# A change to a kernel

A Trainium2 kernel in raw Bass. Each change is traced through the code before it is run; then its result is given, and at the end why.

## The inputs

From the reference program:

~~~python
kernel_name = 'mk_adaln_ffn_d4_seqx_r8_746b77'
~~~

The reference program's inputs, by name, type and shape:

~~~text
x: float32 [64, 32, 512]
itok_B_8_3872: int32 [64]
itok_B_1_14: int32 [64]
itok_B_0_7: int32 [64]
itok_B_9_3973: int32 [64]
L0_cond_log_dt: float32 [32]
L0_cond_C: float32 [32, 64, 2]
L0_cond_log_A_real: float32 [32, 64]
L0_cond_A_imag: float32 [32, 64]
L0_cond_D: float32 [32]
L0_ffn_weight_fp8: float8_e4m3fn [512, 512]
L0_ffn_weight_scale: float32 [1]
L1_cond_weight: float32 [16, 512, 512]
L1_ffn_w1: float32 [1376, 512]
L1_ffn_w2: float32 [1376, 512]
L1_ffn_w3: float32 [512, 1376]
L2_cond_W: float32 [512, 512]
L2_cond_Wr: float32 [8, 512]
L2_cond_A: float32 [8, 16, 512]
L2_cond_B: float32 [8, 512, 16]
L2_ffn_Wq: float32 [64, 512]
L2_ffn_Wr: float32 [48, 64]
L2_ffn_aux_keys: float32 [128, 64]
L2_ffn_aux_values: float32 [128, 512]
L2_ffn_Wvd: float32 [32, 512]
L2_ffn_Wvu: float32 [512, 32]
L2_ffn_Wu1: float32 [128, 512]
L2_ffn_bu1: float32 [128]
L2_ffn_Wu2: float32 [1, 128]
L2_ffn_bu2: float32 [1]
L2_ffn_gate_w1: float32 []
L2_ffn_gate_bias: float32 []
L2_ffn_log_rel: float32 [128]
L3_cond_conv_w: float32 [1, 1, 5]
L3_ffn_W: float32 [512, 512]
L3_ffn_b: float32 [512]
L3_ffn_A: float32 [512, 32]
L3_ffn_Bmat: float32 [32, 512]
L3_ffn_LiMEs: float32 [8, 32]
~~~

## The kernel

This version passes the check below. Parts that the changes do not touch are left out, as marked.

~~~python
import numpy as np
import concourse.bass as bass
from concourse import mybir
from contextlib import ExitStack
f32 = mybir.dt.float32
f16 = mybir.dt.float16
bf16 = mybir.dt.bfloat16
i32 = mybir.dt.int32
u8 = mybir.dt.uint8
u16 = mybir.dt.uint16
ALU = mybir.AluOpType
ACT = mybir.ActivationFunctionType
AX = mybir.AxisListType
P = 128
NB, S, D = 64, 32, 512
TOK = NB * S
DC = D // P
TB = 4
TW = TOK // TB
NT = TW // P
TT = TOK // P
MODES = 64
LA, LC = 16, 32
PAD = P
KROW = PAD + D
GH = 2
HG = S // GH
ADAPT = 16
GB = 4
GX = 4
NGR = (NB + ADAPT * (GB - 1)) // GB
HID = 1376
HCH = [min(P, HID - P * c) for c in range((HID + P - 1) // P)]
NH = len(HCH)
E, R = 8, 16
BOT, RDIM, NSLOT, VB = 64, 48, 128, 32
RANK = 32
BLK = 64
HALF = 1408
SENT = 6
CMULT = LC + LA
ANCH = TOK // 2
# ... lines 43 to 46 left out
BOUNDS = ((NF4[:-1] + NF4[1:]) * np.float32(0.5)).astype(np.float32)
STEPS = (NF4[1:] - NF4[:-1]).astype(np.float32)
STEEP = 2.0 ** 40
ROUND = float(1.5 * 2 ** 23)
# ... lines 51 to 53 left out
TWO_PI = 2 * np.pi
PI_A = float(np.float32(6.28125))
PI_B = float(np.float32(np.round((TWO_PI - 6.28125) * 2 ** 21) / 2 ** 21))
PI_C = float(np.float32(TWO_PI - 6.28125 - PI_B))
C_ID = 0
C_MUL = C_ID + P
C_IOTA = C_MUL + CMULT
C_L = C_IOTA + P
C_PCOL = C_L + DC
C_BND = C_PCOL + 1
C_COLS = C_BND + len(BOUNDS)
def constants():
    c = np.zeros((P, C_COLS), np.float32)
    c[:, C_ID:C_ID + P] = np.eye(P)
    c[:, C_MUL:C_MUL + CMULT] = np.concatenate([np.arange(LC), LC * np.arange(LA)])
    c[:, C_IOTA:C_IOTA + P] = np.arange(P)
    p = np.arange(P)[:, None]
    c[:, C_L:C_L + DC] = np.arange(DC) * P + p
    c[:, C_PCOL] = np.arange(P)
    c[:, C_BND:] = -BOUNDS * np.float32(STEEP)
    diag = (np.arange(NB)[:, None] == (np.arange(TOK) // S)[None, :]).astype(np.float32)
    return c, diag
def build(nc, A, out):
    ctx = ExitStack()
    with ctx:
        def sb(name, shape, dt=f32):
            return ctx.enter_context(nc.sbuf_tensor(name, shape, dt))
        ps = ctx.enter_context(nc.psum_tensor("ps", [P, 8, 512], f32))
        kpad = nc.dram_tensor("kpad", [S, KROW], f32, kind="Internal")
        xkeep = nc.dram_tensor("xkeep", [P, DC, TOK], f32, kind="Internal")
        X = sb("X", [P, DC, TOK])
# ... lines 85 to 87 left out
        Y = yf.rearrange("p (c n) -> p c n", c=DC)
        uf = Up[:, :, :].rearrange("p c n -> p (c n)")
        uc = uf[:, 0:DC * TOK].rearrange("p (c n) -> p c n", c=DC)
        T = sb("T", [P, 2, GH, D])
# ... lines 92 to 96 left out
        def chunk(wf, c):
            return wf[:, c * DC * P:c * DC * P + DC * HCH[c]].rearrange("p (k h) -> p k h", k=DC)
# ... lines 99 to 108 left out
        NTR = LC + 2 * LA
        trig = w1f[:, 0:S * NTR].rearrange("p (h m) -> p h m", h=S)
        dec = w1f[:, S * NTR:S * (NTR + CMULT)].rearrange("p (h m) -> p h m", h=S)
        whole = w2f[:, 0:S * NTR].rearrange("p (h m) -> p h m", h=S)
        n0 = S * NTR
        pc = w2f[:, n0:n0 + S * LA].rearrange("p (h m) -> p h m", h=S)
        pq = w2f[:, n0 + S * LA:n0 + 2 * S * LA].rearrange("p (h m) -> p h m", h=S)
        n0 += 2 * S * LA
        HQ = S // 4
        ksb = w2f[:, n0:n0 + HQ * LC].rearrange("p (h m) -> p h m", h=HQ)
        kdk = w2f[:, n0 + HQ * LC:n0 + 2 * HQ * LC].rearrange("p (h m) -> p h m", h=HQ)
        n0 += 2 * HQ * LC
        sm = w2f[:, n0:n0 + 32 * S].rearrange("p (k h) -> p k h", h=S)
        zpad = w3f[0:S, 5120:5120 + PAD]
        strips = [T[:, i, :, :] for i in range(2)] + [
            w3f[:, 2048 + i * GH * D:2048 + (i + 1) * GH * D].rearrange("p (k l) -> p k l", k=GH) for i in range(3)]
        NS = len(strips)
        w0u = w1f[:, 4992:5504].bitcast(u8).rearrange("p (c o) -> p c o", c=DC)
        w0 = w3f[:, 0:2048].rearrange("p (c o) -> p c o", c=DC)
        h16a = acc[:, 0:1024].bitcast(u16).rearrange("p (c o) -> p c o", c=DC)
        h16b = raw[:, 1, 0:1024].bitcast(u16).rearrange("p (c o) -> p c o", c=DC)
# ... lines 130 to 145 left out
        NWS, WSINC = 3, [16, 32, 16]
        WS = [[w3f[:, o + c * D:o + (c + 1) * D] for c in range(k)] for o, k in ((DC * D, DC), (2 * DC * D, DC - 1), (0, DC))]
        WS[1].append(w1f[:, (NH - 3) * DC * P:(NH - 2) * DC * P])
        NG = 4
# ... lines 150 to 184 left out
        UPS = [(tb, c) for pair in range(0, TB, 2) for c in range(NH) for tb in (pair, pair + 1)]
        DOWNS = [(tb, c) for tb in range(TB) for c in range(NH)]
        in_u = [Up[:, i % DC, i // DC * TW:(i // DC + 1) * TW] for i in range(2 * DC)]
        RING = len(in_y) + len(in_x) + len(in_t) + len(in_u)
        T_FIRST = RING - len(in_t)
        slots, kept_x, after = {}, [], {}
# ... lines 191 to 207 left out
        X_FIRST = min(UPS.index(n) for n in kept_x)
        X_LAST = max(DOWNS.index(n) for n in kept_x)
        free = [0]
        def cut(n, parts=P):
            a = free[0]
            free[0] += n
            assert free[0] <= DC * TOK
            return uf[0:parts, a:a + n]
        def tiles(n, k, parts=P):
            return cut(n * k, parts).rearrange("p (t k) -> p t k", t=n)
# ... lines 218 to 232 left out
        PR = w1f[:, 0:TT * NSLOT].rearrange("p (t k) -> p t k", t=TT)
        PT = w1f[:, 2048:4096]
        SL, ZA, YM = 0, RANK, 2 * RANK
# ... lines 236 to 250 left out
        G = yf[:, TOK:2 * TOK]
# ... lines 252 to 257 left out
        lv = sb("lv", [P, TT])
        lvs = sb("lvs", [P, 2])
        lrn = sb("lrn", [P, TT])
        den = sb("den", [P, TT])
        gq = sb("gq", [P, 6, TT])
        s = {}
        for n in """l_zq g_xs d_nrm m_ready m_used g_nrm d_xs p_w16 a_rk a_v2 p_rke a_kk g_pad d_wz p_va a_va p_lgt a_lgt l_l3 a_w16 d_w16 d_ak d_rmx a_fo g_x2 l_cst l_s4 l_s5 l_w0 l_u l_x l_len l_ids l_kpz l_kp0 l_kp1 l_kp2 l_kp3 l_dsk g_dsk d_kz l_keep l_back l_strip0 l_strip1 l_strip2 l_strip3 l_strip4 l_raw0 l_raw1 l_wa0 l_wa1 l_wa2 l_late l_prep l_l3w
                l_sml l_diag l_bm l_out d_sl
                v_step d_ones d_zp0 d_ang a_ang d_pp p_k d_k d_w0 p_conv d_conv p_ffn0 d_x1
                d_oneh p_ord d_ord p_ad ad_out  d_dq p_qt a_qt p_gu a_silu d_h p_down d_x2
                p_prep a_v1 p_v2 p_lg d_gl a_ge d_gate p_ha a_ha p_gx d_hg p_c2 a_c2 g_xc
                p_tr d_st p_q a_q p_gup a_gu p_lr a_lr p_sc d_am a_pr a_lv p_lv a_sg d_un a_gt
                d_pn p_pt a_pt p_aux d_x3 p_za a_zt d_yd d_ys a_yg d_gex p_gb a_g d_zg p_sl d_mx g_mx d_lg3 a_e3 d_th a_mk
                d_w3 p_wt a_wt p_pm d_zp p_o d_o""".split():
            s[n] = ctx.enter_context(nc.semaphore(n))
        block = ctx.enter_context(nc.Block())
        UNITS = [(1, c) for c in range(NH)] + [(3, q) for q in range(4)]
        NU = len(UNITS)
        LEV = len(BOUNDS)
        PARTS = LEV * NU
        NCV, NF0, NAD = 10, 26, 57
        UP_A = 18
        BANKS0 = [4, 5, 0, 1, 2, 3]
        BANKS_AUX = [6, 7, 4, 5]
        BANKS3 = [2, 3, 6, 7, 4, 5, 0, 1]
        QB = np.cumsum([0] + [2 if k == 1 else (NH + 3) // 4 for k, _ in UNITS]).tolist()
        K_CONV = [min(max(g - 4, 0), NCV) for g in range(HG)]
        K_FFN0 = [NCV + min(2 * (n + 1), NF0) for n in range(TB * DC)]
        AD_LAST = K_FFN0[-1] + NAD
        K_AD = [K_FFN0[-1] + (a + 1) * NAD // ADAPT for a in range(ADAPT)]
        W12 = LEV * NH
        K_UP = [AD_LAST - (-(W12 - AD_LAST) * (n + 1) // UP_A) if n < UP_A else
# ... lines 290 to 292 left out
        def normed(eng, u):
            if u == 0:
                eng.wait_ge(s["g_nrm"], 1)
            else:
                eng.wait_ge(s["d_nrm"], u)
        QBANK = [6 + i % 2 if i < QB[2] else 4 + i % 4 for i in range(QB[NU])]
        def free_bank(i):
            return max([j + 1 for j in range(i) if QBANK[j] == QBANK[i]], default=0)
        def parts_of(K, i, first=0):
            return range(K[i - 1] if i else first, K[i])
        def units_between(a, b):
            return [u for u in range(NU) if a < LEV * (u + 1) <= b]
        def turns_ffn0(n):
            return units_between(K_FFN0[n - 3] if n >= 3 else 0, K_FFN0[n - 2]) if n >= 2 else []
        def turns_ad(a):
            if a == 0:
                return []
            return units_between(K_AD[a - 2] if a >= 2 else K_FFN0[-1], K_AD[a - 1]) + (
                units_between(K_AD[a - 1], K_AD[a]) if a == ADAPT - 1 else [])
        def turns_up(n):
            late = [u for u in units_between(AD_LAST, PARTS)]
            at = {u: min(next(i for i in range(RING) if K_UP[i] >= LEV * (u + 1)) + (1 if u == NU - 2 else 2), RING - 1)
                  for u in late}
            return [u for u in late if at[u] == n]
        def unit_shape(u):
            return (HCH[UNITS[u][1]], 2 * D) if UNITS[u][0] == 1 else (P, HALF)
        def acc_of(u):
            return acc if u % 2 == 0 else tf if u >= 3 else acc_early
        def banks_before(u):
            return QB[u - 1] if u >= 2 else 0
# ... lines 323 to 343 left out
        def down_bank(tb):
            return 4 - 4 * (tb % 2)
        def tok(tb):
            return slice(tb * TW, (tb + 1) * TW)
        def tile(tb, t):
            return slice(tb * TW + t * P, tb * TW + (t + 1) * P)
        @block.sync
        def _(sp):
            halves = [slice(half * MODES, (half + 1) * MODES) for half in range(2)]
            sp.dma_start(sm[:, 0, :], A["log_dt"].partition_broadcast(P)).then_inc(s["l_s4"], 16)
            for r in halves:
                sp.dma_start(sm[r, 1, :], A["log_A_real"]).then_inc(s["l_s4"], 16)
                sp.dma_start(sm[r, 2, :], A["A_imag"]).then_inc(s["l_s4"], 16)
            sp.dma_start(cst[:, :], A["const"]).then_inc(s["l_cst"], 16)
            for r in halves:
                sp.dma_start(sm[r, 3, :], A["C_re"]).then_inc(s["l_s5"], 16)
                sp.dma_start(sm[r, 4, :], A["C_im"]).then_inc(s["l_s5"], 16)
            sp.dma_start(leni[:, 0, :], A["len0"].partition_broadcast(P)).then_inc(s["l_len"], 16)
            sp.dma_start(leni[:, 1, :], A["len3"].partition_broadcast(P)).then_inc(s["l_len"], 16)
            sp.dma_start(w0u, A["w0"].bitcast(u8).rearrange("(c p) o -> p c o", p=P)).then_inc(s["l_w0"], 16)
            sp.dma_start(wsc[:, :], A["w0scale"].partition_broadcast(P)).then_inc(s["l_w0"], 16)
            for c in range(DC):
                sp.dma_start(uc[:, c, :], A["xconv"][c]).then_inc(s["l_u"], 16)
            def load_unit(u):
                kind, c = UNITS[u]
                if u >= 2:
                    sp.wait_ge(s["m_ready"], 15 * (u - 1))
                    sp.wait_ge(s[f"l_raw{u % 2}"], 32 * (u // 2))
                slot = raw[:, u % 2, :]
                got = s[f"l_raw{u % 2}"]
                if kind == 1:
                    h = HCH[c]
                    sp.dma_start(slot[0:h, 0:D], A["w1"][c * P:c * P + h, :]).then_inc(got, 16)
                    sp.dma_start(slot[0:h, D:2 * D], A["w2"][c * P:c * P + h, :]).then_inc(got, 16)
                else:
                    g, q = c // 2, c % 2
                    o = q * (2 * HID - HALF)
                    for k in range(2):
                        cols = slice(k * HALF // 2, (k + 1) * HALF // 2)
                        sp.dma_start(slot[:, cols], A["w3"][g * P:(g + 1) * P, o + cols.start:o + cols.stop]
                                     ).then_inc(got, 16)
            load_unit(0)
            sp.dma_start(X[:, :, :], A["xT"].rearrange("(c p) n -> p c n", p=P)).then_inc(s["l_x"], 16)
            kv = kpad.ap()
            sp.wait_ge(s["d_zp0"], 1)
            sp.dma_start(kv[:, 0:PAD], zpad).then_inc(s["l_kpz"], 16)
            sp.wait_ge(s["g_dsk"], 1)
            for q in range(4):
                sp.dma_start(sm[q * 32:q * 32 + 1, 5, 0:HQ], A["Dskip"][q * HQ:(q + 1) * HQ].rearrange("(a h) -> a h", a=1)
                             ).then_inc(s["l_dsk"], 16)
            kr = kv[:, PAD:KROW].rearrange("h (a c) -> a h c", a=LA)
            sp.wait_ge(s["d_k"], 1)
            for q in range(4):
                sp.dma_start(kr[:, q * HQ:(q + 1) * HQ, :], ksb[q * 32:q * 32 + LA, :, :]).then_inc(s[f"l_kp{q}"], 16)
            sp.wait_ge(s["l_kpz"], 16)
            for g in range(HG):
                if g >= NS:
                    sp.wait_ge(s["p_conv"], g - NS + 1)
                    sp.wait_ge(s[f"l_strip{g % NS}"], 16 * (g // NS))
                if g * GH % HQ == 0:
                    sp.wait_ge(s[f"l_kp{g * GH // HQ}"], 16)
                sp.dma_start(strips[g % NS], bass.AP(kpad, g * GH * KROW + 1, [[1, P], [KROW, GH], [1, D]])
                             ).then_inc(s[f"l_strip{g % NS}"], 16)
                if g == NS - 1:
                    sp.wait_ge(s["d_w0"], 1)
                    load_unit(1)
                for u in units_between(K_CONV[g - NS - 1] if g > NS else 0, K_CONV[g - NS]) if g >= NS else []:
                    load_unit(u + 2)
            def keep(tb):
                sp.wait_ge(s["d_x1"], (tb + 1) * DC)
                sp.dma_start(xkeep.ap()[:, :, tok(tb)], X[:, :, tok(tb)]).then_inc(s["l_keep"], 16)
            def load_adapter(a):
                w = a % NWS
                if w == 1:
                    sp.dma_start(w3f[:, 2 * DC * D:2 * DC * D + (DC - 1) * D].rearrange("p (c o) -> p c o", c=DC - 1),
                                 A["wa"][a][0:(DC - 1) * P, :].rearrange("(c p) o -> p c o", p=P)).then_inc(s["l_wa1"], 16)
                    sp.dma_start(WS[1][DC - 1], A["wa"][a][(DC - 1) * P:, :]).then_inc(s["l_wa1"], 16)
                else:
                    o = DC * D if w == 0 else 0
                    sp.dma_start(w3f[:, o:o + DC * D].rearrange("p (c o) -> p c o", c=DC),
                                 A["wa"][a].rearrange("(c p) o -> p c o", p=P)).then_inc(s[f"l_wa{w}"], 16)
            sp.wait_ge(s["p_conv"], HG)
            load_adapter(0)
            load_adapter(1)
# ... lines 428 to 480 left out
        def _(pool):
            nc.gpsimd.memset(sm[:, 5, :], 0.0).then_inc(s["g_dsk"], 1)
            nc.gpsimd.memset(kdk, 0.0).then_inc(s["g_dsk"], 1)
            pool.dma_start(idc_i[:, :], A["ids"].rearrange("(n a) -> n a", a=1)).then_inc(s["l_ids"], 16)
            pool.dma_start(idr_i[:, :], A["ids"].partition_broadcast(NB)).then_inc(s["l_ids"], 16)
            for dst, src in ((l2r[:, :, :], A["wr"].rearrange("(c p) o -> p c o", p=P)), (rq48[:, :], A["wrq"]),
                             (akT[0:BOT, :], A["akT"]),
                             (akT[BOT:BOT + 1, :], A["log_rel"].partition_broadcast(1)),
                             (kk[BOT:BOT + 1, 0:NSLOT], A["log_rel"].partition_broadcast(1)),
                             (bu1[:, :], A["bu1"].rearrange("(n a) -> n a", a=1)), (wu2[:, :], A["wu2"]),
                             (gsc[:, 0:1], A["gate_w1"].partition_broadcast(P)),
                             (gsc[:, 1:2], A["gate_bias"].partition_broadcast(P)),
                             (gsc[:, 2:3], A["bu2"].partition_broadcast(P)),
                             (b3[:, :], A["b3"]), (b8[:, :], A["b3row"][0:E].partition_broadcast(P)),
                             (lim[:, :], A["lim"]), (limT[:, :], A["limT"]),
                             (cw[hi64, :], A["conv_w"].partition_broadcast(NB)),
                             (lc_i[hi64, :], A["len3"].rearrange("(n a) -> n a", a=1))):
                pool.dma_start(dst, src).then_inc(s["l_sml"], 16)
            for q in range(4):
                src = A["lang"][q]
                pool.dma_start(lan_i[q * S:(q + 1) * S, :], src.partition_broadcast(S)).then_inc(s["l_sml"], 16)
            pool.wait_ge(s["l_dsk"], 64)
            pool.wait_ge(s["g_dsk"], 2)
            nc.gpsimd.tensor_copy(kdk[:, :, 0], sm[:, 5, 0:HQ]).then_inc(s["g_dsk"], 1)
            h, w = unit_shape(0)
            pool.wait_ge(s["d_rmx"], 1)
            r = raw[0:h, 0, 0:w].rearrange("p (n k) -> p n k", k=BLK)
            nc.gpsimd.tensor_tensor(r, r, rmax[0:h, 0:w // BLK].unsqueeze(2).to_broadcast([h, w // BLK, BLK]),
                                    ALU.mult).then_inc(s["g_nrm"], 1)
            pool.wait_ge(s["d_ord"], 1)
            first = [pool.value_load(order[0:1, GX + i:GX + i + 1], min_val=0, max_val=NB - 1) for i in range(12)]
            pool.wait_ge(s["d_x1"], TB * DC)
            pool.sem_inc(s["g_xs"], GX - GB + 1)
            for i, b in enumerate(first):
                pool.tensor_copy(Y[:, :, (GX + i) * S:(GX + i + 1) * S], X[:, :, bass.ds(b * S, S)]).then_inc(s["g_xs"], 1)
            with pool.Fori(GX // 4 + 3, NB // 4) as t:
                bs = [pool.value_load(order[0:1, bass.ds(t * 4 + i, 1)], min_val=0, max_val=NB - 1) for i in range(4)]
                for i, b in enumerate(bs):
                    pool.tensor_copy(Y[:, :, bass.ds(t * (4 * S) + i * S, S)], X[:, :, bass.ds(b * S, S)]).then_inc(s["g_xs"], 1)
            nc.gpsimd.memset(Yp[:, DC * TOK:], 0.0).then_inc(s["g_xs"], GB)
            pool.wait_ge(s["l_back"], 16 * TB)
            for tb in range(TB - 2):
                pool.wait_ge(s["a_fo"], tb + 1)
                with pool.Fori(0, TW // S // 4) as t:
                    bs = [pool.value_load(order[0:1, bass.ds(t * 4 + (tb * (TW // S) + i), 1)], min_val=0, max_val=NB - 1)
                          for i in range(4)]
                    for i, b in enumerate(bs):
                        pool.tensor_tensor(X[:, :, bass.ds(b * S, S)], X[:, :, bass.ds(b * S, S)],
                                           fo[tb][:, :, bass.ds(t * (4 * S) + i * S, S)], ALU.add
                                           ).then_inc(s["g_x2"], 1)
            pool.wait_ge(s["p_down"], TB * NH)
            nc.gpsimd.memset(wz[:, :, 2 * E:ZA], 0.0).then_inc(s["g_pad"], 1)
            nc.gpsimd.memset(w3f[0:YM, 0:TOK], 0.0).then_inc(s["g_pad"], 1)
            for tb in range(TB):
                pool.wait_ge(s["a_c2"], tb + 1)
                pool.wait_ge(s["p_c2"], tb + 1)
                nc.gpsimd.tensor_tensor(X[:, :, tok(tb)], X[:, :, tok(tb)], Y[:, :, tok(tb)], ALU.add
                                        ).then_inc(s["g_xc"], 1)
            pool.wait_ge(s["d_mx"], 1)
            nc.gpsimd.partition_all_reduce(gm2, mx2, P, bass.bass_isa.ReduceOp.absmax).then_inc(s["g_mx"], 1)
        NSML = 16 * 20
        @block.scalar
        def _(act):
            act.wait_ge(s["d_ang"], 1)
            nc.scalar.activation(dec, dec, ACT.Exp).then_inc(s["a_ang"], 1)
            turn1 = float(np.float32(2 * 3.1415925))
            nc.scalar.activation(sm[:, 10, :], sm[:, 13, :], ACT.Sin, scale=-turn1).then_inc(s["a_ang"], 1)
            nc.scalar.activation(sm[:, 11, :], sm[:, 8, :], ACT.Sin, scale=turn1).then_inc(s["a_ang"], 1)
            nc.scalar.activation(sm[:, 12, :], sm[:, 8, :], ACT.Sin, scale=turn1 / 2).then_inc(s["a_ang"], 1)
            act.wait_ge(s["d_ang"], 2)
            nc.scalar.activation(trig, whole, ACT.Sin, scale=-turn1).then_inc(s["a_ang"], 1)
            def level(m):
                u, i = divmod(m, LEV)
                h, w = unit_shape(u)
                normed(act, u)
                if m >= 2:
                    act.wait_ge(s["m_used"], m - 1)
                nc.scalar.activation(above[0:h, m % 2, 0:w], raw[0:h, u % 2, 0:w], ACT.Relu,
                                     scale=STEEP, bias=cst[0:h, C_BND + i:C_BND + i + 1]).then_inc(s["m_ready"], 1)
            def evac_quant(u):
                for m, pairs in enumerate(quant_dests(u)):
                    act.wait_ge(s["p_qt"], QB[u] + m + 1)
                    for dst, src in pairs:
                        last = nc.scalar.activation(dst, src, ACT.Copy)
                    last.then_inc(s["a_qt"], 1)
# ... lines 566 to 590 left out
            def layer1_out(tb):
                act.wait_ge(s["p_down"], (tb + 1) * NH)
                b0 = down_bank(tb)
                nc.scalar.activation(fo[tb], ps[:, b0:b0 + 4, :], ACT.Copy).then_inc(s["a_fo"], 1)
# ... lines 595 to 623 left out
            def logits(tb):
                act.wait_ge(s["p_lgt"], tb + 1)
                if tb:
                    act.wait_ge(s["p_lg"], tb)
                nc.scalar.activation(lgT, ps[:, 1, 0:P], ACT.Copy).then_inc(s["a_lgt"], 1)
            def rank_in(tb):
                act.wait_ge(s["p_ha"], tb + 1)
                if tb:
                    act.wait_ge(s["d_hg"], tb)
                nc.scalar.activation(ha, ps[:, 0, :], ACT.Copy).then_inc(s["a_ha"], 1)
                act.wait_ge(s["d_gl"], tb + 1)
                nc.scalar.activation(ge, ge, ACT.Exp).then_inc(s["a_ge"], 1)
# ... lines 636 to 668 left out
            def turned(tb):
                act.wait_ge(s["p_pt"], tb + 1)
                nc.scalar.activation(PT[:, tok(tb)], ps[:, 4 + tb % 2, :], ACT.Copy).then_inc(s["a_pt"], 1)
            def slices(tb):
                act.wait_ge(s["p_za"], tb + 1)
                nc.scalar.activation(zt[:, tok(tb)], ps[0:YM, tb, :], ACT.Copy).then_inc(s["a_zt"], 1)
# ... lines 675 to 687 left out
            act.wait_ge(s["d_th"], 1)
            nc.scalar.activation(mk3, mk3, ACT.Sigmoid, scale=2.0).then_inc(s["a_mk"], 1)
            for k in range(2):
                act.wait_ge(s["p_wt"], k + 1)
                nc.scalar.activation(wT[:, k * 512:(k + 1) * 512], ps[0:E, k, :], ACT.Copy).then_inc(s["a_wt"], 1)
        @block.tensor
        def _(pe):
            def mm(o, l, r, start, stop, **kw):
                return nc.tensor.matmul(o, l, r, start=start, stop=stop, **kw)
            pe.wait_ge(s["d_pp"], 1)
            pe.wait_ge(s["d_kz"], 1)
            for i in range(HQ):
                for q in range(4):
                    h = q * HQ + i
                    last = mm(ps[q * 32:q * 32 + LA, 6, i * LC:(i + 1) * LC], pc[:, h, :], trig[:, h, 0:LC], True, True)
            last.then_inc(s["p_k"], 1)
            pe.wait_ge(s["l_cst"], 16)
            pe.wait_ge(s["d_ones"], 1)
            pe.wait_ge(s["d_oneh"], 1)
            mm(ps[0:1, 5, 0:NB], cst[0:NB, C_PCOL:C_PCOL + 1], oneh[:, 0:NB], True, True)
            mm(ps[0:1, 5, NB:NB + ADAPT + 1], ones[0:NB, 0:1], oneh[:, NB:], True, True).then_inc(s["p_ord"], 1)
            def turn_unit(u):
                kind, c = UNITS[u]
# ... lines 711 to 722 left out
                        groups.append([(ps[0:HCH[i], QBANK[n + m], (i - c0) * P:(i - c0 + 1) * P],
                                        acc[:, o + i * P:o + i * P + HCH[i]], P) for i in range(c0, min(c0 + 4, NH))])
                for m, group in enumerate(groups):
                    if free_bank(n + m):
                        pe.wait_ge(s["a_qt"], free_bank(n + m))
                    elif n + m < 2:
                        pe.wait_ge(s["d_k"], 1)
                    else:
                        pe.wait_ge(s["d_x1"], TB * DC)
                    for dst, src, h in group:
                        last = nc.tensor.transpose(dst, src, ident[0:h, 0:h])
                    last.then_inc(s["p_qt"], 1)
            pe.wait_ge(s["l_u"], 16 * DC)
            for g in range(HG):
                pe.wait_ge(s[f"l_strip{g % NS}"], 16 * (g // NS + 1))
                if g >= 6:
                    pe.wait_ge(s["d_conv"], g - 5)
# ... lines 740 to 747 left out
                last.then_inc(s["p_conv"], 1)
            pe.wait_ge(s["d_conv"], HG)
            pe.wait_ge(s["d_w0"], 1)
            pe.wait_ge(s["d_ord"], 1)
            bounds = []
# ... lines 753 to 783 left out
            def up(n):
                tb, c = UPS[n]
                h = HCH[c]
                if tb == 0:
                    pe.wait_ge(s["a_qt"], QB[c + 1])
                if n >= 2:
                    pe.wait_ge(s["d_h"], n - 1)
                for wf, bk in ((w1f, n % 2), (w2f, 2 + n % 2)):
                    for k in range(DC):
                        last = mm(ps[0:h, bk, :], chunk(wf, c)[:, k, :], Up[:, k, tok(tb)], k == 0, k == DC - 1)
                last.then_inc(s["p_gu"], 1)
            def down(n):
                tb, c = DOWNS[n]
                h = HCH[c]
                pe.wait_ge(s["d_h"], UPS.index((tb, c)) + 1)
                if c == 0 and tb >= 2:
                    pe.wait_ge(s["a_fo"], tb - 1)
                if c == 0 and tb == 1:
                    pe.wait_ge(s["d_h"], TB * NH)
                for oc in range(DC):
                    last = mm(ps[:, down_bank(tb) + oc, :], W3T[0:h, c, oc * P:(oc + 1) * P], slots[tb, c][0:h, :], c == 0, c == NH - 1)
                last.then_inc(s["p_down"], 1)
# ... lines 806 to 843 left out
            def logits(tb):
                if tb >= 2:
                    pe.wait_ge(s["a_q"], tb - 1)
                for c in range(DC):
                    for t in range(NT):
                        last = mm(ps[32 * t:32 * t + E, 1, 0:P], l2r[:, c, :], X[:, c, tile(tb, t)], c == 0, c == DC - 1)
                last.then_inc(s["p_lgt"], 1)
            def rank_in(tb):
                for c in range(DC):
                    last = mm(ps[:, 0, :], l2a[:, c, :], X[:, c, tok(tb)], c == 0, c == DC - 1)
                last.then_inc(s["p_ha"], 1)
            def turn_logits(tb):
                pe.wait_ge(s["a_lgt"], tb + 1)
                nc.tensor.transpose(ps[:, 2, 0:P], lgT, ident).then_inc(s["p_lg"], 1)
# ... lines 858 to 924 left out
            def slices(tb):
                if tb == 0:
                    pe.wait_ge(s["a_q"], TB)
                if tb == 2:
                    pe.wait_ge(s["d_st"], TT)
                pe.wait_ge(s["g_xc"], tb + 1)
                for c in range(DC):
                    mm(ps[:, tb, :], wz[:, c, :], X[:, c, tok(tb)], c == 0, False)
            def slices_aux(tb):
                pe.wait_ge(s["a_pt"], tb + 1)
                mm(ps[:, tb, :], va, PT[:, tok(tb)], False, True).then_inc(s["p_za"], 1)
            def turn_probs(tb):
                pe.wait_ge(s["d_pn"], tb + 1)
                if tb >= 2:
                    pe.wait_ge(s["a_pt"], tb - 1)
                for t in range(NT):
                    last = nc.tensor.transpose(ps[:, 4 + tb % 2, t * P:(t + 1) * P], PR[:, tb * NT + t, :], ident)
                last.then_inc(s["p_pt"], 1)
# ... lines 943 to 954 left out
            def aux(n):
                tb, oc = n // DC, n % DC
                if n >= 4:
                    pe.wait_ge(s["d_x3"], n - 3)
                mm(ps[:, BANKS_AUX[n % 4], :], v2[:, oc * P:(oc + 1) * P], PT[:, tok(tb)], True, True).then_inc(s["p_aux"], 1)
# ... lines 960 to 976 left out
            def spread_gate(tb):
                pe.wait_ge(s["d_gex"], tb + 1)
                if tb >= 2:
                    pe.wait_ge(s["a_g"], tb - 1)
                else:
                    pe.wait_ge(s["a_zt"], tb + 1)
                    pe.wait_ge(s["d_yd"], tb + 1)
                mm(ps[:, tb % 2, :], ones[:, :], gex[tb], True, True).then_inc(s["p_gb"], 1)
            def ranks(tb):
                if tb == 0:
                    pe.wait_ge(s["a_wt"], 2)
                mm(ps[:, tb // 2, tb % 2 * 256:tb % 2 * 256 + 256], lim4[:, :], wT[:, tb * 256:(tb + 1) * 256], True, True
                   ).then_inc(s["p_pm"], 1)
            def lift(n):
                tb, oc = n // DC, n % DC
                pe.wait_ge(s["d_zp"], tb + 1)
                g = slice(oc * RANK, (oc + 1) * RANK)
                mm(ps[:, BANKS3[n % 8], :], bm4[g, :], zq[g, tok(tb)], False, True).then_inc(s["p_o"], 1)
# ... lines 995 to 1026 left out
        def _(dve):
            V = nc.vector
            count = [0]
            def link(ins):
                count[0] += 1
                ins.then_inc(s["v_step"], 1)
                dve.wait_ge(s["v_step"], count[0])
            def tt(o, a, b, op):
                link(V.tensor_tensor(o, a, b, op))
            def ts(o, a, x, y, op0, op1):
                link(V.tensor_scalar(o, a, x, y, op0, op1))
            def stt(o, a, x, b, op0, op1):
                link(V.scalar_tensor_tensor(out=o, in0=a, scalar=x, in1=b, op0=op0, op1=op1))
            V.memset(ones[:, :], 1.0).then_inc(s["d_ones"], 1)
            V.memset(zpad, 0.0).then_inc(s["d_zp0"], 1)
            V.memset(ps[:, 6, 0:HQ * LC], 0.0).then_inc(s["d_kz"], 1)
            dve.wait_ge(s["l_s4"], 80)
            sl_ = [sm[:, i, :] for i in range(32)]
            ldt, lar, aim, cre, cim = sl_[0:5]
            def expm1(x, y, one, w):
                k, r, p, sc_ = w
                ts(k, x, LOG2E, ROUND, ALU.mult, ALU.add)
                ts(k, k, ROUND, -126.0, ALU.subtract, ALU.max)
                stt(r, k, -LN2_HI, x, ALU.mult, ALU.add)
                stt(r, k, -LN2_LO, r, ALU.mult, ALU.add)
                ts(p, r, 1.0 / 40320, None, ALU.mult, ALU.bypass)
                for c in (1.0 / 5040, 1.0 / 720, 1.0 / 120, 1.0 / 24, 1.0 / 6, 0.5, 1.0):
                    stt(p, p, c, r, ALU.add, ALU.mult)
                ts(sc_.bitcast(i32), k, 127.0, float(2 ** 23), ALU.add, ALU.mult)
                tt(p, p, sc_, ALU.mult)
                if one:
                    ts(sc_, sc_, -1.0, None, ALU.add, ALU.bypass)
                tt(y, p, sc_, ALU.add)
# ... lines 1060 to 1072 left out
            ts(sl_[9], f_, 0.25, None, ALU.add, ALU.bypass)
            ts(n_, sl_[9], ROUND, None, ALU.add, ALU.bypass)
            stt(n_, n_, ROUND, sl_[9], ALU.subtract, ALU.subtract)
            dve.wait_ge(s["l_cst"], 16)
            mul = cst[:, C_MUL:C_MUL + CMULT].unsqueeze(1).to_broadcast([P, S, CMULT])
            V.tensor_tensor(dec, a_.unsqueeze(2).to_broadcast([P, S, CMULT]), mul, ALU.mult).then_inc(s["d_ang"], 1)
            tt(trig[:, :, 0:CMULT], f_.unsqueeze(2).to_broadcast([P, S, CMULT]), mul, ALU.mult)
            ts(trig[:, :, CMULT:], trig[:, :, LC:CMULT], 0.25, None, ALU.add, ALU.bypass)
            ts(trig[0:MODES, :, 0:LC], trig[0:MODES, :, 0:LC], 0.25, None, ALU.add, ALU.bypass)
            ts(whole, trig, ROUND, None, ALU.add, ALU.bypass)
            V.scalar_tensor_tensor(out=whole, in0=whole, scalar=ROUND, in1=trig, op0=ALU.subtract, op1=ALU.subtract
                                   ).then_inc(s["d_ang"], 1)
            expm1(a_, sl_[18], True, [sl_[19], sl_[20], sl_[21], sl_[22]])
            em1 = sl_[18]
            dve.wait_ge(s["a_ang"], 4)
            dve.wait_ge(s["l_s5"], 64)
            cb, sb_, hb = sl_[10], sl_[11], sl_[12]
            t1, t2, zr, zi, dn, rr, ri, yr, yi, cr, ci = sl_[19:30]
# ... lines 1091 to 1100 left out
            def cmul(xr, xi, ar, ai, br, bi):
                tt(t1, ar, br, ALU.mult)
                tt(t2, ai, bi, ALU.mult)
                tt(xr, t1, t2, ALU.subtract)
                tt(t1, ar, bi, ALU.mult)
                tt(t2, ai, br, ALU.mult)
                tt(xi, t1, t2, ALU.add)
            cmul(yr, yi, cre, cim, zr, zi)
            cmul(cr, ci, yr, yi, rr, ri)
            al, be = sl_[30], sl_[31]
            lo, hi = slice(0, MODES), slice(MODES, P)
            ts(al[lo], cr[lo], 2.0, None, ALU.mult, ALU.bypass)
            ts(al[hi], ci[hi], -2.0, None, ALU.mult, ALU.bypass)
            ts(be[lo], ci[lo], -2.0, None, ALU.mult, ALU.bypass)
            ts(be[hi], cr[hi], -2.0, None, ALU.mult, ALU.bypass)
            dve.wait_ge(s["a_ang"], 5)
            tt(trig[:, :, 0:LC], trig[:, :, 0:LC], dec[:, :, 0:LC], ALU.mult)
            tt(pc, trig[:, :, CMULT:], al.unsqueeze(2).to_broadcast([P, S, LA]), ALU.mult)
            tt(pq, trig[:, :, LC:CMULT], be.unsqueeze(2).to_broadcast([P, S, LA]), ALU.mult)
            tt(pc, pc, pq, ALU.add)
            V.tensor_tensor(pc, pc, dec[:, :, LC:], ALU.mult).then_inc(s["d_pp"], 1)
            dve.wait_ge(s["p_k"], 1)
            dve.wait_ge(s["g_dsk"], 3)
            V.tensor_tensor(ksb, ps[:, 6, 0:HQ * LC].rearrange("p (h c) -> p h c", c=LC), kdk, ALU.add).then_inc(s["d_k"], 1)
            dve.wait_ge(s["l_ids"], 32)
            link(V.tensor_copy(idc[:, :], idc_i[:, :]))
            link(V.tensor_copy(keyr[:, :], idr_i[:, :]))
            ts(idc[:, :], idc[:, :], 0.0, float(ADAPT - 1), ALU.max, ALU.min)
            ts(keyr[:, :], keyr[:, :], 0.0, float(ADAPT - 1), ALU.max, ALU.min)
            stt(keyc[:, :], idc[:, :], float(NB), cst[0:NB, C_PCOL:C_PCOL + 1], ALU.mult, ALU.add)
# ... lines 1131 to 1136 left out
            def start_unit(u):
                h, w = unit_shape(u)
                nb = w // BLK
                dve.wait_ge(s[f"l_raw{u % 2}"], 32 * (u // 2 + 1))
                r = raw[0:h, u % 2, 0:w].rearrange("p (n k) -> p n k", k=BLK)
                am_ = amax[0:h, u % 2, 0:nb]
                if u == 1:
                    normed(dve, 0)
                link(V.tensor_reduce(am_, r, AX.X, ALU.max, apply_absolute_value=True))
                link(V.tensor_scalar(rmax[0:h, 0:nb], am_, 0.0, None, ALU.is_equal))
                tt(rmax[0:h, 0:nb], rmax[0:h, 0:nb], am_, ALU.add)
                V.reciprocal(rmax[0:h, 0:nb], rmax[0:h, 0:nb]).then_inc(s["d_rmx"], 1)
                dve.wait_ge(s["d_rmx"], u + 1)
                if u == 0:
                    return
                V.tensor_tensor(r, r, rmax[0:h, 0:nb].unsqueeze(2).to_broadcast([h, nb, BLK]), ALU.mult
                                ).then_inc(s["d_nrm"], 1)
                normed(dve, u)
            def level(m):
                u, i = divmod(m, LEV)
                h, w = unit_shape(u)
                ac = acc_of(u)[0:h, 0:w]
                if m == LEV:
                    for q in range(4):
                        dve.wait_ge(s[f"l_kp{q}"], 16)
                if i == 0 and banks_before(u):
                    dve.wait_ge(s["p_qt"], banks_before(u))
                if i == 5 and u + 1 < NU:
                    start_unit(u + 1)
                dve.wait_ge(s["m_ready"], m + 1)
                src = above[0:h, m % 2, 0:w]
                if i == 0:
                    V.tensor_scalar(ac, src, float(STEPS[0]), float(NF4[0]), ALU.min, ALU.add
                                    ).then_inc(s["m_used"], 1)
                else:
                    V.scalar_tensor_tensor(out=ac, in0=src, scalar=float(STEPS[i]), in1=ac,
                                           op0=ALU.min, op1=ALU.add).then_inc(s["m_used"], 1)
                dve.wait_ge(s["m_used"], m + 1)
                if i == LEV - 1:
                    nb = w // BLK
                    acb = ac.rearrange("p (n k) -> p n k", k=BLK)
                    V.tensor_tensor(acb, acb, amax[0:h, u % 2, 0:nb].unsqueeze(2).to_broadcast([h, nb, BLK]), ALU.mult
                                    ).then_inc(s["d_dq"], 1)
                    dve.wait_ge(s["d_dq"], u + 1)
            def conv_out(g):
                dve.wait_ge(s["p_conv"], g + 1)
                V.tensor_tensor(Y.rearrange("p c (b s) -> p c s b", s=S)[:, :, g * GH:(g + 1) * GH, :],
                                ps[:, g % 6, :].rearrange("p (c k b) -> p c k b", c=DC, k=GH),
                                mnat[:, :, :].unsqueeze(2).to_broadcast([P, DC, GH, NB]), ALU.mult
                                ).then_inc(s["d_conv"], 1)
            start_unit(0)
            dve.wait_ge(s["l_w0"], 32)
            link(V.tensor_copy(h16a, w0u))
            link(V.tensor_scalar(h16b, h16a, 0x7F, 7, ALU.bitwise_and, ALU.logical_shift_left))
            link(V.tensor_scalar(h16a, h16a, 0x80, 8, ALU.bitwise_and, ALU.logical_shift_left))
            link(V.tensor_tensor(h16a, h16a, h16b, ALU.bitwise_or))
            V.tensor_scalar(w0, h16a.bitcast(f16), 256.0, None, ALU.mult).then_inc(s["d_w0"], 1)
            dve.wait_ge(s["p_ord"], 1)
            link(V.tensor_copy(order[:, 0:NB], ps[0:1, 5, 0:NB]))
            n_, m_, w_, e_ = (cnt[:, i, :] for i in range(4))
            link(V.tensor_copy(gord[:, 0:ADAPT + 1], ps[0:1, 5, NB:NB + ADAPT + 1]))
            tt(n_, gord[:, 1:ADAPT + 1], gord[:, 0:ADAPT], ALU.subtract)
            ts(m_, n_, 1.0 / GB, 0.5 - 0.5 / GB, ALU.mult, ALU.add)
# ... lines 1200 to 1214 left out
            stt(gord[:, ADAPT + 1:], giota, float(GB), gord[:, ADAPT + 1:], ALU.mult, ALU.add)
            V.tensor_copy(order[:, NB:], gord[:, :]).then_inc(s["d_ord"], 1)
            dve.wait_ge(s["l_len"], 32)
            link(V.tensor_copy(lenf[:, :, :], leni[:, :, :]))
            for c in range(DC):
                link(V.tensor_scalar(mnat[:, c, :], lenf[:, 0, :], cst[:, C_L + c:C_L + c + 1], None, ALU.is_gt))
            for g in range(HG):
                for k in parts_of(K_CONV, g):
                    level(k)
                conv_out(g)
            dve.wait_ge(s["l_x"], 16)
            for n in range(TB * DC):
                tb, oc = n // DC, n % DC
                if n == (TB - 1) * DC:
                    first = [dve.value_load(order[0:1, i:i + 1], min_val=0, max_val=NB - 1) for i in range(GX)]
                for k in parts_of(K_FFN0, n, K_CONV[-1]):
                    level(k)
# ... lines 1232 to 1235 left out
            for i, b in enumerate(first):
                dve.tensor_copy(Y[:, :, i * S:(i + 1) * S], X[:, :, bass.ds(b * S, S)]).then_inc(s["d_xs"], 1)
            dve.wait_ge(s["d_conv"], HG)
            for c in range(DC):
                link(V.tensor_scalar(mnat[:, c, :], lenf[:, 1, :], cst[:, C_L + c:C_L + c + 1], None, ALU.is_gt))
# ... lines 1241 to 1243 left out
            def hidden(n):
                h = HCH[UPS[n][1]]
                dve.wait_ge(s["a_silu"], n + 1)
                if n >= RING:
                    dve.wait_ge(s["p_down"], after[n] + 1)
                if n == T_FIRST:
                    dve.wait_ge(s["p_qt"], QB[NU - 1])
                if n == X_FIRST:
                    dve.wait_ge(s["l_keep"], 16 * TB)
                    dve.wait_ge(s["g_xs"], NB - GB + 1)
                V.tensor_tensor(slots[UPS[n]][0:h, :], sg[n % 2][0:h, :], ps[0:h, 2 + n % 2, :], ALU.mult
                                ).then_inc(s["d_h"], 1)
# ... lines 1256 to 1291 left out
            V.tensor_scalar(akT[0:BOT, :], akT[0:BOT, :], float(BOT ** -0.5), None, ALU.mult).then_inc(s["d_ak"], 1)
# ... lines 1293 to 1313 left out
            V.tensor_copy(wz[:, :, YM:], mnat[:, :, :]).then_inc(s["d_wz"], 1)
            dve.wait_ge(s["l_l3w"], 16)
            V.tensor_copy(wz[:, :, 0:E], l3w[:, :, 0:E]).then_inc(s["d_wz"], 1)
# ... lines 1317 to 1366 left out
            def add_aux(tb):
                for oc in range(DC):
                    n = tb * DC + oc
                    dve.wait_ge(s["p_aux"], n + 1)
                    V.tensor_tensor(X[:, oc, tok(tb)], X[:, oc, tok(tb)], ps[:, BANKS_AUX[n % 4], :], ALU.add
                                    ).then_inc(s["d_x3"], 1)
# ... lines 1373 to 1437 left out
def kernel(**inputs):
# ... lines 1439 to 1469 left out
    arrays, A = {}, {}
    for name, a in lay.items():
        a = _np.ascontiguousarray(a)
        arrays[f"in_{name}"] = a
        A[name] = nc.dram_tensor(f"in_{name}", a.shape, _mybir.dt.from_np(a.dtype), kind="ExternalInput").ap()
    out = nc.dram_tensor("out_T", (D, TOK), f32, kind="ExternalOutput").ap()
# ... lines 1476 to 1479 left out
~~~

## The check

Each version is built for the chip and then run in the instruction-level simulator with its race detector on. The run must end, and the outputs must be finite and agree with the reference within bounds. A version can fail by a data race, a semaphore race, a deadlock, NaN or inf, wrong values, a read of memory that it has not written, or a refusal by the build. The simulator fills memory that was never written with NaN and refuses most reads of bytes that still belong to an earlier tile.

## Change 1, to the kernel above

~~~diff
--- before.py
+++ after.py
@@ -114,7 +114,7 @@
         pc = w2f[:, n0:n0 + S * LA].rearrange("p (h m) -> p h m", h=S)
         pq = w2f[:, n0 + S * LA:n0 + 2 * S * LA].rearrange("p (h m) -> p h m", h=S)
         n0 += 2 * S * LA
-        HQ = S // 4
+        HQ, HF, HE = S // 4, S // 2, S // 8
         ksb = w2f[:, n0:n0 + HQ * LC].rearrange("p (h m) -> p h m", h=HQ)
         kdk = w2f[:, n0 + HQ * LC:n0 + 2 * HQ * LC].rearrange("p (h m) -> p h m", h=HQ)
         n0 += 2 * HQ * LC
@@ -389,22 +389,27 @@
             sp.dma_start(kv[:, 0:PAD], zpad).then_inc(s["l_kpz"], 16)
             sp.wait_ge(s["g_dsk"], 1)
             for q in range(4):
-                sp.dma_start(sm[q * 32:q * 32 + 1, 5, 0:HQ], A["Dskip"][q * HQ:(q + 1) * HQ].rearrange("(a h) -> a h", a=1)
-                             ).then_inc(s["l_dsk"], 16)
+                sp.dma_start(sm[q * 32:q * 32 + 1, 5, 0:HQ].rearrange("p (f i) -> p f i", f=2),
+                             A["Dskip"].rearrange("(a f q i) -> a q f i", a=1, f=2, q=4)[:, q]).then_inc(s["l_dsk"], 16)
             kr = kv[:, PAD:KROW].rearrange("h (a c) -> a h c", a=LA)
-            sp.wait_ge(s["d_k"], 1)
-            for q in range(4):
-                sp.dma_start(kr[:, q * HQ:(q + 1) * HQ, :], ksb[q * 32:q * 32 + LA, :, :]).then_inc(s[f"l_kp{q}"], 16)
+            def store_k(f):
+                sp.wait_ge(s["d_k"], f + 1)
+                for q in range(4):
+                    h = f * HF + q * HE
+                    sp.dma_start(kr[:, h:h + HE, :], ksb[q * 32:q * 32 + LA, f * HE:(f + 1) * HE, :]).then_inc(s[f"l_kp{q}"], 16)
+            store_k(0)
             sp.wait_ge(s["l_kpz"], 16)
             for g in range(HG):
                 if g >= NS:
                     sp.wait_ge(s["p_conv"], g - NS + 1)
                     sp.wait_ge(s[f"l_strip{g % NS}"], 16 * (g // NS))
-                if g * GH % HQ == 0:
-                    sp.wait_ge(s[f"l_kp{g * GH // HQ}"], 16)
+                if g * GH % HE == 0:
+                    sp.wait_ge(s[f"l_kp{g * GH // HE % 4}"], 16 * (g * GH // HF + 1))
                 sp.dma_start(strips[g % NS], bass.AP(kpad, g * GH * KROW + 1, [[1, P], [KROW, GH], [1, D]])
                              ).then_inc(s[f"l_strip{g % NS}"], 16)
-                if g == NS - 1:
+                if g == NS - 2:
+                    store_k(1)
+                if g == HG // 2:
                     sp.wait_ge(s["d_w0"], 1)
                     load_unit(1)
                 for u in units_between(K_CONV[g - NS - 1] if g > NS else 0, K_CONV[g - NS]) if g >= NS else []:
@@ -547,8 +552,10 @@
             nc.scalar.activation(sm[:, 10, :], sm[:, 13, :], ACT.Sin, scale=-turn1).then_inc(s["a_ang"], 1)
             nc.scalar.activation(sm[:, 11, :], sm[:, 8, :], ACT.Sin, scale=turn1).then_inc(s["a_ang"], 1)
             nc.scalar.activation(sm[:, 12, :], sm[:, 8, :], ACT.Sin, scale=turn1 / 2).then_inc(s["a_ang"], 1)
-            act.wait_ge(s["d_ang"], 2)
-            nc.scalar.activation(trig, whole, ACT.Sin, scale=-turn1).then_inc(s["a_ang"], 1)
+            for f in range(2):
+                hs = slice(f * HF, (f + 1) * HF)
+                act.wait_ge(s["d_ang"], f + 2)
+                nc.scalar.activation(trig[:, hs, :], whole[:, hs, :], ACT.Sin, scale=-turn1).then_inc(s["a_ang"], 1)
             def level(m):
                 u, i = divmod(m, LEV)
                 h, w = unit_shape(u)
@@ -694,13 +701,14 @@
         def _(pe):
             def mm(o, l, r, start, stop, **kw):
                 return nc.tensor.matmul(o, l, r, start=start, stop=stop, **kw)
-            pe.wait_ge(s["d_pp"], 1)
-            pe.wait_ge(s["d_kz"], 1)
-            for i in range(HQ):
-                for q in range(4):
-                    h = q * HQ + i
-                    last = mm(ps[q * 32:q * 32 + LA, 6, i * LC:(i + 1) * LC], pc[:, h, :], trig[:, h, 0:LC], True, True)
-            last.then_inc(s["p_k"], 1)
+            pe.wait_ge(s["d_kz"], 2)
+            for f in range(2):
+                pe.wait_ge(s["d_pp"], f + 1)
+                for i in range(HE):
+                    for q in range(4):
+                        h = f * HF + q * HE + i
+                        last = mm(ps[q * 32:q * 32 + LA, 6 + f, i * LC:(i + 1) * LC], pc[:, h, :], trig[:, h, 0:LC], True, True)
+                last.then_inc(s["p_k"], 1)
             pe.wait_ge(s["l_cst"], 16)
             pe.wait_ge(s["d_ones"], 1)
             pe.wait_ge(s["d_oneh"], 1)
@@ -726,7 +734,7 @@
                     if free_bank(n + m):
                         pe.wait_ge(s["a_qt"], free_bank(n + m))
                     elif n + m < 2:
-                        pe.wait_ge(s["d_k"], 1)
+                        pe.wait_ge(s["d_k"], 2)
                     else:
                         pe.wait_ge(s["d_x1"], TB * DC)
                     for dst, src, h in group:
@@ -1039,7 +1047,8 @@
                 link(V.scalar_tensor_tensor(out=o, in0=a, scalar=x, in1=b, op0=op0, op1=op1))
             V.memset(ones[:, :], 1.0).then_inc(s["d_ones"], 1)
             V.memset(zpad, 0.0).then_inc(s["d_zp0"], 1)
-            V.memset(ps[:, 6, 0:HQ * LC], 0.0).then_inc(s["d_kz"], 1)
+            for f in range(2):
+                V.memset(ps[:, 6 + f, 0:HE * LC], 0.0).then_inc(s["d_kz"], 1)
             dve.wait_ge(s["l_s4"], 80)
             sl_ = [sm[:, i, :] for i in range(32)]
             ldt, lar, aim, cre, cim = sl_[0:5]
@@ -1076,12 +1085,15 @@
             dve.wait_ge(s["l_cst"], 16)
             mul = cst[:, C_MUL:C_MUL + CMULT].unsqueeze(1).to_broadcast([P, S, CMULT])
             V.tensor_tensor(dec, a_.unsqueeze(2).to_broadcast([P, S, CMULT]), mul, ALU.mult).then_inc(s["d_ang"], 1)
-            tt(trig[:, :, 0:CMULT], f_.unsqueeze(2).to_broadcast([P, S, CMULT]), mul, ALU.mult)
-            ts(trig[:, :, CMULT:], trig[:, :, LC:CMULT], 0.25, None, ALU.add, ALU.bypass)
-            ts(trig[0:MODES, :, 0:LC], trig[0:MODES, :, 0:LC], 0.25, None, ALU.add, ALU.bypass)
-            ts(whole, trig, ROUND, None, ALU.add, ALU.bypass)
-            V.scalar_tensor_tensor(out=whole, in0=whole, scalar=ROUND, in1=trig, op0=ALU.subtract, op1=ALU.subtract
-                                   ).then_inc(s["d_ang"], 1)
+            def angles(f):
+                hs = slice(f * HF, (f + 1) * HF)
+                tt(trig[:, hs, 0:CMULT], f_[:, hs].unsqueeze(2).to_broadcast([P, HF, CMULT]), mul[:, hs, :], ALU.mult)
+                ts(trig[:, hs, CMULT:], trig[:, hs, LC:CMULT], 0.25, None, ALU.add, ALU.bypass)
+                ts(trig[0:MODES, hs, 0:LC], trig[0:MODES, hs, 0:LC], 0.25, None, ALU.add, ALU.bypass)
+                ts(whole[:, hs, :], trig[:, hs, :], ROUND, None, ALU.add, ALU.bypass)
+                V.scalar_tensor_tensor(out=whole[:, hs, :], in0=whole[:, hs, :], scalar=ROUND, in1=trig[:, hs, :],
+                                       op0=ALU.subtract, op1=ALU.subtract).then_inc(s["d_ang"], 1)
+            angles(0)
             expm1(a_, sl_[18], True, [sl_[19], sl_[20], sl_[21], sl_[22]])
             em1 = sl_[18]
             dve.wait_ge(s["a_ang"], 4)
@@ -1113,15 +1125,25 @@
             ts(al[hi], ci[hi], -2.0, None, ALU.mult, ALU.bypass)
             ts(be[lo], ci[lo], -2.0, None, ALU.mult, ALU.bypass)
             ts(be[hi], cr[hi], -2.0, None, ALU.mult, ALU.bypass)
-            dve.wait_ge(s["a_ang"], 5)
-            tt(trig[:, :, 0:LC], trig[:, :, 0:LC], dec[:, :, 0:LC], ALU.mult)
-            tt(pc, trig[:, :, CMULT:], al.unsqueeze(2).to_broadcast([P, S, LA]), ALU.mult)
-            tt(pq, trig[:, :, LC:CMULT], be.unsqueeze(2).to_broadcast([P, S, LA]), ALU.mult)
-            tt(pc, pc, pq, ALU.add)
-            V.tensor_tensor(pc, pc, dec[:, :, LC:], ALU.mult).then_inc(s["d_pp"], 1)
-            dve.wait_ge(s["p_k"], 1)
-            dve.wait_ge(s["g_dsk"], 3)
-            V.tensor_tensor(ksb, ps[:, 6, 0:HQ * LC].rearrange("p (h c) -> p h c", c=LC), kdk, ALU.add).then_inc(s["d_k"], 1)
+            def factors(f):
+                hs = slice(f * HF, (f + 1) * HF)
+                dve.wait_ge(s["a_ang"], 5 + f)
+                tt(trig[:, hs, 0:LC], trig[:, hs, 0:LC], dec[:, hs, 0:LC], ALU.mult)
+                tt(pc[:, hs, :], trig[:, hs, CMULT:], al[:, hs].unsqueeze(2).to_broadcast([P, HF, LA]), ALU.mult)
+                tt(pq[:, hs, :], trig[:, hs, LC:CMULT], be[:, hs].unsqueeze(2).to_broadcast([P, HF, LA]), ALU.mult)
+                tt(pc[:, hs, :], pc[:, hs, :], pq[:, hs, :], ALU.add)
+                V.tensor_tensor(pc[:, hs, :], pc[:, hs, :], dec[:, hs, LC:], ALU.mult).then_inc(s["d_pp"], 1)
+            def skip_term(f):
+                o = slice(f * HE, (f + 1) * HE)
+                dve.wait_ge(s["p_k"], f + 1)
+                dve.wait_ge(s["g_dsk"], 3)
+                V.tensor_tensor(ksb[:, o, :], ps[:, 6 + f, 0:HE * LC].rearrange("p (h c) -> p h c", c=LC), kdk[:, o, :], ALU.add
+                                ).then_inc(s["d_k"], 1)
+            factors(0)
+            angles(1)
+            skip_term(0)
+            factors(1)
+            skip_term(1)
             dve.wait_ge(s["l_ids"], 32)
             link(V.tensor_copy(idc[:, :], idc_i[:, :]))
             link(V.tensor_copy(keyr[:, :], idr_i[:, :]))
@@ -1158,7 +1180,7 @@
                 ac = acc_of(u)[0:h, 0:w]
                 if m == LEV:
                     for q in range(4):
-                        dve.wait_ge(s[f"l_kp{q}"], 16)
+                        dve.wait_ge(s[f"l_kp{q}"], 32)
                 if i == 0 and banks_before(u):
                     dve.wait_ge(s["p_qt"], banks_before(u))
                 if i == 5 and u + 1 < NU:
@@ -1185,12 +1207,6 @@
                                 mnat[:, :, :].unsqueeze(2).to_broadcast([P, DC, GH, NB]), ALU.mult
                                 ).then_inc(s["d_conv"], 1)
             start_unit(0)
-            dve.wait_ge(s["l_w0"], 32)
-            link(V.tensor_copy(h16a, w0u))
-            link(V.tensor_scalar(h16b, h16a, 0x7F, 7, ALU.bitwise_and, ALU.logical_shift_left))
-            link(V.tensor_scalar(h16a, h16a, 0x80, 8, ALU.bitwise_and, ALU.logical_shift_left))
-            link(V.tensor_tensor(h16a, h16a, h16b, ALU.bitwise_or))
-            V.tensor_scalar(w0, h16a.bitcast(f16), 256.0, None, ALU.mult).then_inc(s["d_w0"], 1)
             dve.wait_ge(s["p_ord"], 1)
             link(V.tensor_copy(order[:, 0:NB], ps[0:1, 5, 0:NB]))
             n_, m_, w_, e_ = (cnt[:, i, :] for i in range(4))
@@ -1218,10 +1234,19 @@
             link(V.tensor_copy(lenf[:, :, :], leni[:, :, :]))
             for c in range(DC):
                 link(V.tensor_scalar(mnat[:, c, :], lenf[:, 0, :], cst[:, C_L + c:C_L + c + 1], None, ALU.is_gt))
+            def dequantise_w0():
+                dve.wait_ge(s["l_w0"], 32)
+                link(V.tensor_copy(h16a, w0u))
+                link(V.tensor_scalar(h16b, h16a, 0x7F, 7, ALU.bitwise_and, ALU.logical_shift_left))
+                link(V.tensor_scalar(h16a, h16a, 0x80, 8, ALU.bitwise_and, ALU.logical_shift_left))
+                link(V.tensor_tensor(h16a, h16a, h16b, ALU.bitwise_or))
+                V.tensor_scalar(w0, h16a.bitcast(f16), 256.0, None, ALU.mult).then_inc(s["d_w0"], 1)
             for g in range(HG):
                 for k in parts_of(K_CONV, g):
                     level(k)
                 conv_out(g)
+                if g == 3:
+                    dequantise_w0()
             dve.wait_ge(s["l_x"], 16)
             for n in range(TB * DC):
                 tb, oc = n // DC, n % DC
~~~

### Trace

1. Inventory, in the diff's order.
 - `HQ, HF, HE` = 8, 16, 4.
 - Sync: the `Dskip` loads into `sm[.,5,.]` are permuted. `store_k(f)` makes two rounds of stores on the same four `l_kp{q}`. The strip waits, the place of `store_k(1)` and the place of `load_unit(1)` (g 4 to 8) change.
 - ACT: `trig` Sin runs in two halves; waits are `d_ang` 2 and 3, signals `a_ang` 5 and 6.
 - PE: kernel matmuls in two halves, PSUM banks 6 and 7, `d_pp` 1 and 2, `p_k` 1 and 2. `turn_unit` waits `d_k` 2.
 - DVE: two memsets (`d_kz` 2), `angles`, `factors`, `skip_term`, `l_kp` waits of 32, and `dequantise_w0` after `conv_out(3)`.

2. Head order. The matmul uses h = f*16 + q*4 + i, written to quadrant q, column block i of bank 6+f. `skip_term(f)` puts that at `ksb[:, f*4+i]`. `store_k` sends `ksb[q*32:..., f*4:f*4+4]` to `kr[:, f*16+q*4 : +4]`. First: f=0,q=0 gives heads 0–3. Middle: f=0,q=3 gives 12–15. Last: f=1,q=3 gives 28–31. The `Dskip` view `(a f q i) -> a q f i` sliced at q yields (f, i), which lands at column f*4+i, the same order `kdk` uses. The layout agrees.

3. Banks. Could DVE read bank 6 while PE writes it? The f=0 half ends with `p_k`=1, `skip_term(0)` waits for that, and f=1 writes bank 7 only. The memsets finish before PE by `pe.wait_ge(s["d_kz"], 2)`. A later transposition into bank 6 or 7 waits `d_k` 2, after both reads. Each matmul has start and stop true in its own columns and accumulates nothing, so clearing written-bits in a quadrant loses no sum. This closes.

4. Angle halves. `d_ang` counts `dec`=1, `angles(0)`=2, `angles(1)`=3; ACT's f=0 waits 2 and f=1 waits 3. `factors(0)` waits `a_ang` 5 and touches half 0; `angles(1)` writes only half 1 of `trig` and `whole`. `factors(1)` waits 6. The chain factors(0), angles(1), skip_term(0), factors(1), skip_term(1) has no cycle: ACT f=1 needs only `angles(1)`, and PE f=1 only `factors(1)`. `angles(1)` reads `f_` after the complex arithmetic. Printed scratch there is `sl_[10:13]`, 18–22 and 19–31, while ACT's `sm[:, 8, :]` input is apparently `f_`; lines 1060 to 1072 and 1091 to 1100 are left out, so nothing is claimed about them. `mul[:, hs, :]` slices a broadcast axis, legal as a zero-step pattern.

5. `dequantise_w0` later. `h16a` lies in `acc`, first used by `level(0)`. `K_CONV[g] = min(max(g-4,0),10)`, so level 0 is at g=5, after the dequantisation at g=3. `h16b` lies in `raw[:,1]`, and `load_unit(1)` follows `sp.wait_ge(s["d_w0"], 1)` at g=8. `start_unit(1)` runs at level 5, g=10, waiting `l_raw1` 32; Sync passes g=8 on `p_conv` 4, long before. `w0u` at `w1f` 4992:5504 clears `trig` (0:2048) and `dec` (2048:3584). `w0` at `w3f` 0:2048 clears the strips (2048:5120). PE waits `d_w0` after the convolution. The move holds.

6. Removed waits. `d_w0` at g=4 used to hold strips 5 and on. Does a strip need it? Strip 0 is `T[:,0]`; its reload waits `p_conv` 1, so the `d_w0` wait was not its guard. Bank 5, which holds the order results, is reused at conv g=5; in the old order `d_w0` was signalled before those copies, so it never covered them either. Lines 740 to 747 are left out.

7. `l_kp{q}` over the strip loop. Strip wait: `if g * GH % HE == 0`, i.e. even g, on index g*2//4 % 4, value 16*(g*2//16 + 1).
 - g=0: `l_kp0` ≥ 16. g=2: `l_kp1` ≥ 16. g=4: `l_kp2` ≥ 16. g=6: `l_kp3` ≥ 16.
 - g=8: `l_kp0` ≥ 32, and so on to g=14: `l_kp3` ≥ 32.

 The values of 32 need both DMAs complete, so they are sound. Strips 8 to 15 then read heads 16–31 after their stores. DVE's waits of 32 before unit 1 are sound likewise.

8. When is the second DMA on each semaphore issued? `if g == NS - 2: store_k(1)` with NS=5 gives g=3. By then Sync has passed `l_kp0` ≥ 16 (g=0) and `l_kp1` ≥ 16 (g=2). Nothing has waited on `l_kp2` or `l_kp3`. `store_k(1)` waits only `d_k` 2, which comes from DVE after `p_k` 2; none of that chain depends on the first stores having landed. So the second DMAs on `l_kp2` and `l_kp3` are issued while the first may still be in flight.

9. Does that matter? At g=4 Sync waits `l_kp2` ≥ 16, meaning the first store. The increments now come from two DMAs. The Trainium skill's page on DMA says a DMA's 16 is made of increments from engines that finish independently, that HWDGE writes the 16−k part at once, and that with two DMAs in flight sharing one semaphore a wait can pass before the first has landed. Concretely, the second store's early increments plus part of the first's can reach 16, and strip 4 (heads 8 and 9) would read `kpad` rows not wholly stored. The same holds at g=6 for `l_kp3`. Does same-queue order save it? The same page says completion is not FIFO per issuing engine. Elsewhere this kernel guards against the shape: `sp.wait_ge(s[f"l_strip{g % NS}"], 16 * (g // NS))` before reusing a strip semaphore, and `l_raw` in `load_unit`. No such line stands before `store_k(1)` for q=2 and 3.

10. Weighing. Layout, banks, halves, the `w0` move and liveness hold on the printed lines. The fault found is that waits `l_kp2` ≥ 16 and `l_kp3` ≥ 16 can be met by increments of two unordered DMAs. It is a property of the program order, not of one timing, so a race detector should see it at g=3 to g=4, before wrong values would show. The forecast is a semaphore race; a pass remains possible only if the detector goes by actual arrival, since the first stores normally land long before `d_k` reaches 2.

Verdict before the run: it fails with a semaphore race (chance of passing: 17 in 100).

### Result

The version failed with a semaphore race.

~~~text
SemaphoreRace: SP (I-98) waits for semaphore $136 l_kp2 >= 16, which can be met by SP (I-83) (incremented it to 16) and also by SP (I-95) (incremented it to 32): on hardware the wait may pass after either.
~~~

## Trying a fix

Steps 8 and 9 found this fault. I-83 is the first store on `l_kp2`, I-95 the second from `store_k(1)` at g=3, and I-98 the wait for 16 at g=4. `l_kp3` has the same slip before g=6; `l_kp0` and `l_kp1` were waited for earlier.

~~~diff
--- before.py
+++ after.py
@@ -397,4 +397,6 @@
                 for q in range(4):
                     h = f * HF + q * HE
+                    if f:
+                        sp.wait_ge(s[f"l_kp{q}"], 16)
                     sp.dma_start(kr[:, h:h + HE, :], ksb[q * 32:q * 32 + LA, f * HE:(f + 1) * HE, :]).then_inc(s[f"l_kp{q}"], 16)
             store_k(0)
~~~

Each second store is now issued after a wait for the first store's 16 on the same semaphore, so the later waits for 16 at g=4 and g=6 cannot be met by mixed increments. The counts stay 16 and 32. The first stores depend on nothing after this wait, so no cycle arises. The remaining risk is a fault that this one hid, in the left-out lines around bank 5, the complex arithmetic or the late `dequantise_w0`. Chance of passing: 87 in 100.

The patched version failed with a data race.

~~~text
RaceCondition: Single-core race (core 0)
WRITE(acc) without proper synchronization with prior op READ(acc) which is DVE instruction #146, but this WRITE is only synchronized with DVE instructions through #145.
Prior Instruction I-6814 : DVE TensorScalarPtr wait:S[v_step]>=127 out=[dt.float32@W3T_set:[[5632, 128], [1, 2048]]] in=[dt.float16@acc_set:[[2816, 128], [1, 2048]], 256] op0=AluOpType.mult reverse0=False op1=AluOpType.bypass reverse1=False apply_transpose=False is_tensor_scalar_addr=False is_scalar_tensor_tensor=False is_tensor_tensor_scan=False negate_second_output=False  update:S[d_w0]++1
[cut]
~~~

### A second try, on top of the first

The semaphore race on `l_kp2` is gone, so the first cause was right, and a fault that it hid now shows. The prior instruction reads `acc` as float16, multiplies by 256 and increments `d_w0`: the last line of `dequantise_w0`, reading `h16a`. It is DVE instruction #146, and a later write of `acc` is ordered only through #145. The message is cut before it names that writer. Recounted, `K_CONV` gives level 0 at g=5, and its first operation writes `acc`. Between it and the dequantisation at g=3, DVE waits for `p_conv` and `m_ready`, neither of which follows #146. In the old place, linked operations came after the multiply and their `v_step` waits covered it; the move took that cover away. A repair must make DVE wait for `d_w0`, best right after the multiply, where it covers every later use.

~~~diff
--- before.py
+++ after.py
@@ -1244,4 +1244,5 @@
                 link(V.tensor_tensor(h16a, h16a, h16b, ALU.bitwise_or))
                 V.tensor_scalar(w0, h16a.bitcast(f16), 256.0, None, ALU.mult).then_inc(s["d_w0"], 1)
+                dve.wait_ge(s["d_w0"], 1)
             for g in range(HG):
                 for k in parts_of(K_CONV, g):
~~~

DVE now waits for its own multiply to finish before `conv_out(4)` and level 0, so the read of `h16a` is ordered before any later write of `acc`. The semaphore is incremented only once, by the instruction just before, so the wait cannot block and alters no count. The other moved or halved DVE operations are linked, disjoint or followed by a wait on the printed lines. Left-out users of `acc` or of bank 5 keep some risk. Chance of passing: 85 in 100.

The patched version passed the check.

The patched version passed, in the simulator only and not on a chip. Both waits cure their faults. The first gives up the overlap of the second stores with the first ones still in flight: Sync now holds strip 4 until `l_kp3` has its first 16 as well. The second makes DVE finish its multiply before `conv_out(4)`; a wait placed at level 0 would be later and was not tried. The second try said that a repair must wait for `d_w0`; that was too strict, since a wait for a later DVE operation, as `link` makes, had covered the multiply in the old place. It also took level 0 as the writer from the printed code, because the message is cut before it names one. The check reported nothing further.

## Why change 1 failed

The first rule is that a wait for a count made by DMAs is safe against another DMA's increment that it did not count only if that increment is ordered after the wait or after the counted ones. It rests on the message, and the Trainium skill's DMA page agrees. Before the change each `l_kp{q}` had a single store. On a chip strip 4 could be loaded from `kpad` rows not yet stored; no run shows that.

The second rule is the check's: it does not take program order on DVE as ending an earlier read before a later write, and no run shows whether a chip would spoil the read here. The Trainium skill's VectorE page warns of the neighbouring case, a read after a write with no semaphore between. `h16a` had been covered by the operations through `link` that followed it.

The trace in hindsight. Steps 8 and 9 decided the verdict: step 8 listed which `l_kp` waits Sync had passed before g=3, and step 9 gave the rule.

Step 5 was wrong in "The move holds", and step 10 repeated it for the `w0` move. Its order of loops was right, with level 0 at g=5 after g=3, but it took program order for completion, and the data race followed once the semaphore race was gone.

Step 4 rested on left-out lines for `f_`, and step 6 left lines 740 to 747 unseen. The remark in step 10 on when the first stores normally land was a guess. The result shows that the check goes by which increments can meet a wait. The patched version keeps the two halves, banks and head order, so the simulator accepts them; it settles nothing about the chip.

To carry over. When one DMA round is split into two that reuse a semaphore, list for each semaphore which wait on the first round has been passed before the second is issued. When a block of instructions is moved, find what used to wait for its last one, and check that something still does before its operands are written again or its result is used.
